# A change to a kernel

A Trainium2 kernel in raw Bass for eight cores. Each change is traced through the code before it is run; then its result is given, and at the end why.

## The inputs

From the reference program:

~~~python
kernel_name = 'mk_adj_resnorm_d2_adj_256_ad6de9'
~~~

The reference program's inputs, by name, type and shape, before any split over the cores:

~~~text
x: float32 [16, 1024, 256]
adj: float32 [16, 1024, 1024]
L0_gnn_W1: float32 [5, 256, 512]
L0_gnn_b1: float32 [5, 512]
L0_gnn_W2: float32 [5, 512, 256]
L0_gnn_b2: float32 [5, 256]
L0_gnn_fusion_w: float32 [5]
L1_gnn_w_se: float32 [3, 256]
L1_gnn_b_se: float32 [3]
L1_gnn_conv1_w: float32 [256, 256, 1]
L1_gnn_bn1_g: float32 [256]
L1_gnn_bn1_b: float32 [256]
L1_gnn_bn1_m: float32 [256]
L1_gnn_bn1_v: float32 [256]
L1_gnn_conv2_w: float32 [256, 256, 17]
L1_gnn_bn2_g: float32 [256]
L1_gnn_bn2_b: float32 [256]
L1_gnn_bn2_m: float32 [256]
L1_gnn_bn2_v: float32 [256]
L1_gnn_w_msg: float32 [256, 256]
L1_gnn_b_msg: float32 [256]
L1_gnn_w_ih: float32 [768, 512]
L1_gnn_b_ih: float32 [768]
L1_gnn_w_hh: float32 [768, 256]
L1_gnn_b_hh: float32 [768]
~~~

## The kernel

This version passes the check below. Parts that the changes do not touch are left out, as marked.

~~~python
from contextlib import ExitStack
import numpy as np
import concourse.bass as bass
from concourse import mybir
P = 128
NCORES = 8
NB, N, D = 16, 1024, 256
B = NB // NCORES
DC = D // P
NT = N // P
H2 = N // 2
DH = 512
HC = DH // P
GROUPS = [list(range(25)), [0, 1, 2, 3, 4, 5, 6, 7, 8], [0, 9, 10, 11, 12, 13, 14],
          [6, 7, 8, 12, 13, 14], [3, 4, 5, 9, 10, 11]]
NG = len(GROUPS)
GN = 25
GP = 32
GR = B * GP
# ... lines 20 to 37 left out
    def sem(self, name):
        return self.ctx.enter_context(self.nc.semaphore(f"{self.tag}_{name}"))
class Region:
    def __init__(self, nc, start, size):
        self.nc, self.end, self.limit = nc, start, start + size
    def sb(self, name, shape, dt=F32):
        at = self.end
        self.end += -(-4 * int(np.prod(shape[1:])) // 32) * 32
        assert self.end <= self.limit, (name, self.end - self.limit)
        return self.nc.alloc_sbuf_tensor_at(name, shape, dt, offset=at)
class Shared:
    pass
def products(nc, out, pairs, start=True, stop=True):
    last = None
    steps = [(a, b) for ah, al, bh, bl in pairs for a, b in ((ah, bh), (ah, bl), (al, bh))]
    for k, (a, b) in enumerate(steps):
        last = nc.tensor.matmul(out, a, b, start=start and k == 0, stop=stop and k == len(steps) - 1)
    return last
def whole_program(nc, t):
    with ExitStack() as ctx:
        m = Space(nc, ctx, "f")
        TAP_BYTES = 4 * DC * NPAIR * D
        STREAM_BYTES = 4 * 2 * DC * 2 * PQ
        SLOTS = 3
        at = [-(-nc.sbuf_base // 32) * 32]
        def region(size):
            at[0] += size
            return Region(nc, at[0] - size, size)
        f = Shared()
        x_place = region(2 * 4 * B * DC * N)
        xhi = f.xhi = x_place.sb("xhi", [P, B, DC, N], F32R)
        xlo = f.xlo = x_place.sb("xlo", [P, B, DC, N], F32R)
        pair_place = region(TAP_BYTES)
        pairs = Region(nc, pair_place.end, TAP_BYTES).sb("pairs", [P, DC, NPAIR, D])
        y = f.y = Region(nc, pair_place.end, TAP_BYTES).sb("y", [P, DC, B, N])
        f.ylo = pair_place.sb("ylo", [P, DC, B, N], F32R)
        w2_place = Region(nc, pair_place.end - 4 * DC * B * N, TAP_BYTES)
        f.even, f.odd = region(TAP_BYTES), region(TAP_BYTES)
        even = Region(nc, f.even.end, TAP_BYTES).sb("even", [P, DC, NPAIR, D])
        odd = Region(nc, f.odd.end, TAP_BYTES).sb("odd", [P, DC, NPAIR, D])
        f.taps = region(4 * 4 * DC * 3 * D)
        taps_place = Region(nc, f.taps.end, 4 * 4 * DC * 3 * D)
        whi = taps_place.sb("whi", [P, 2, DC * 3, D], F32R)
        wlo = taps_place.sb("wlo", [P, 2, DC * 3, D], F32R)
        f.h = region(4 * 2 * DC * 4 * HQ)
        h4 = Region(nc, f.h.end, 4 * 2 * DC * 4 * HQ).sb("h4", [P, 2 * DC, 4, HQ])
        early_at = at[0]
        f.p = region(STREAM_BYTES)
        Pt = Region(nc, f.p.end, STREAM_BYTES).sb("Pt", [P, 2 * DC, 2, PQ])
        f.stream_hi = [region(STREAM_BYTES) for _k in range(SLOTS)]
        f.stream_lo = [region(STREAM_BYTES) for _k in range(SLOTS)]
        Dhi = Region(nc, f.stream_hi[0].end, SLOTS * STREAM_BYTES).sb("Dhi", [P, SLOTS, 2 * DC, 2, PQ], F32R)
        Dt = Region(nc, f.stream_lo[0].end, SLOTS * STREAM_BYTES).sb("Dt", [P, SLOTS, 2 * DC, 2, PQ])
        Dlo = Region(nc, f.stream_lo[0].end, SLOTS * STREAM_BYTES).sb("Dlo", [P, SLOTS, 2 * DC, 2, PQ], F32R)
        f.sums = region(2 * 4 * DC * 2 * H2)
        sums_place = Region(nc, f.sums.end, 2 * 4 * DC * 2 * H2)
        M0 = sums_place.sb("M0", [P, DC, 2, H2])
        Y0 = sums_place.sb("Y0", [P, DC, 2, H2])
        g = Region(nc, early_at, f.sums.end - early_at)
        x1 = Region(nc, f.sums.end, 4 * B * NT * D).sb("x1", [P, B, NT, D])
        w1 = g.sb("w1", [P, NG, DC, DH])
        w2 = [(g if k == 0 else w2_place).sb(f"w2_{k}", [P, HC, D])[:, :, :] for k in range(NG)]
        x0T = g.sb("x0T", [P, DC, GR])
        small = g.sb("small", [GR, 2 * NG * GR + GR + 2 * NG])
        gmask, geye = [small[:, k * NG * GR:(k + 1) * NG * GR].rearrange("p (g n) -> p g n", g=NG) for k in range(2)]
        adj0, member, fw = [small[:, 2 * NG * GR + a:2 * NG * GR + b] for a, b in (
            (0, GR), (GR, GR + NG), (GR + NG, GR + 2 * NG))]
# ... lines 105 to 118 stand in the diff
        w1_place = Region(nc, f.taps.end + 4 * DC * 3 * D, 4 * DC * 3 * D)
        w1stage = w1_place.sb("w1stage", [P, DC, D])
        w1hi = w1_place.sb("w1hi", [P, DC, D], F32R)
        w1lo = w1_place.sb("w1lo", [P, DC, D], F32R)
        stats = g.sb("stats", [P, B, NT, 6])
        mv = g.sb("mv", [P, B, NT, 2])
        mark = g.sb("mark", [P, 1])
        veps, rstd, negmean, offset = [g.sb(n, [P, B, NT]) for n in ("veps", "rstd", "negmean", "offset")]
        f.spare = region(nc.sbuf_usable_end // 32 * 32 - at[0])
        ident = f.spare.sb("ident", [P, P])
        bn = f.spare.sb("bn", [P, 2, 4, DC])
        bnp = f.spare.sb("bnp", [P, 2, DC])
        scale = f.spare.sb("scale", [P, 2, DC])
        shift = f.spare.sb("shift", [P, 2, DC])
        minus_scale = f.spare.sb("minus_scale", [P, DC])
        half = f.half = f.spare.sb("half", [P, B * NT])
        pY = [m.bank(f"pY{k}") for k in range(4)]
        pT = [m.bank(f"pT{k}") for k in range(2)]
        pH = [m.bank(f"pH{k}") for k in range(2)]
        ld = m.sem("x0T_loaded")
        gl = m.sem("group_constants_loaded")
        il = m.sem("ident_loaded")
        x_ld = [m.sem(f"x_loaded{k}") for k in range(4)]
        cl = m.sem("conv_constants_loaded")
        w1l = [m.sem(f"w1_loaded{k}") for k in range(NG)]
        w2l = [m.sem(f"w2_loaded{k}") for k in range(NG)]
        b1l = m.sem("b1_loaded")
        b2l = m.sem("b2_loaded")
        wl = m.sem("taps_loaded")
        x_st = m.sem("x1_stored")
        hset = m.sem("half_set")
        pads = m.sem("pads_zeroed")
        dve = m.sem("dve_chain")
        pw = m.sem("degree_powered")
# ... lines 153 to 158 stand in the diff
        gr = m.sem("group_bank_read")
        om = m.sem("group_out_multiplied")
        orr = m.sem("group_out_read")
        ar = m.sem("group_out_weighted")
        fr_g = m.sem("group_fused")
        bst = m.sem("bn_stats_done")
        bag = m.sem("mean_var_done")
        fadd = m.sem("fused_added")
        vep = m.sem("var_eps_done")
        rst = m.sem("rstd_done")
        x1r = m.sem("x1_ready")
        xt = m.sem("x1_transposed")
        xhr = m.sem("x1T_hi_ready")
        xlr = m.sem("x1T_lo_ready")
        cw = m.sem("conv1_weights_split")
        c1 = m.sem("conv1_multiplied")
        hr = m.sem("h_ready")
        chain = m.sem("bn_chain")
        pows = m.sem("bn_powered")
        gs0 = m.sem("first_pairs_summed")
        gs = m.sem("pairs_summed")
        outer_r = m.sem("outer_taps_summed")
        mid_r = m.sem("inner_taps_ready")
        ts = m.sem("taps_summed_by_dma")
        yb = m.sem("y_begun")
        wh = m.sem("tap_hi_ready")
        wo = m.sem("tap_lo_ready")
        pr = m.sem("P_ready")
        dr0 = m.sem("D_first_half_ready")
        dr = m.sem("D_ready")
        dh = m.sem("D_hi_ready")
        dl = m.sem("D_lo_ready")
        c2 = m.sem("conv2_multiplied")
        mr0 = m.sem("M_first_ready")
        sr = m.sem("sums_ready")
        yi = m.sem("y_set")
        ya = m.sem("y_added")
        PS = (1, 0, 2)
        SUMS = [(c, j, 3 * a + max(0, k - 1)) for a, c in enumerate(PS) for k, j in enumerate((0, 3, 1, 2))]
        NS, ND = len(SUMS), 9
        ADDS = {0: (0,), 3: (1,), 1: (0, 1), 2: (0, 1)}
        START = {j: [(0, 0), (1, 1), (0, 3)] for j in (0, 1, 2)} | {3: [(1, 0), (0, 2), (1, 3)]}
        LAST_USE = [max(n for n, sm in enumerate(SUMS) if sm[2] == k) for k in range(ND)]
        OPS = [(n, odd, co) for n, sm in enumerate(SUMS) if n > 1 for odd in ADDS[sm[1]] for co in range(DC)]
        OPS_TO = [sum(o[0] <= n for o in OPS) for n in range(NS)]
        STREAM_AT = {LAST_USE[k - SLOTS] + 1: k for k in range(SLOTS, ND)}
        DW = PQ - 1
        PHASES = [((0,), range(4, 8)), ((1,), range(4, 8)), ((0, 1), range(1, 4)), ((0, 1), range(0, 1))]
        PHASE_TILES = [[(b, k) for b in bs for k in ks] for bs, ks in PHASES]
        TILES_TO = [sum(len(p) for p in PHASE_TILES[:n + 1]) for n in range(len(PHASES))]
        UNITS = [((0,), range(4, 8), 4), ((1,), range(4, 8), 8), ((0,), range(1, 4), 11), ((1,), range(1, 4), 14),
                 ((0, 1), range(0, 1), 16)]
        NU = len(UNITS)
        X1_STORES = 16 * sum(len(u[0]) for u in UNITS)
        def span(e):
            bs, ks, _n = UNITS[e]
            return slice(bs[0], bs[-1] + 1), slice(ks[0] * P, (ks[-1] + 1) * P)
        def part_of(bank, e):
            bs, ks, _n = UNITS[e]
            return bank[:, 0:len(bs) * len(ks) * P].rearrange("p (b w) -> p b w", b=len(bs))
        def taps(c, i):
            if c == 1:
                return pairs[:].rearrange("p c k n -> p (c k) n")[:, i::3, :]
            return (even, odd)[c // 2][:].rearrange("p c k n -> p (c k) n")[:, i::3, :]
        def tap_source(n):
            c, j, _k = SUMS[n]
            return taps(c, {0: 0, 3: 2, 1: 2 if n < 4 else 0, 2: 1}[j]), j in (1, 2)
        FILLS = [(w[0], int(w[1])) for w in "U0 U1 T0 U2 U3 U4 H0 H1 S0 H2 S1 O0 H3 S2 O1 H4 S3 O2 S4 O3 O4".split()]
        ACT_FILLS = [w for w in FILLS if w[0] in "UHS"]
        def bank_of(step, k):
            return pY[FILLS.index((step, k)) % 4]
        def x_bank(e, ci):
            return pY[ci] if e in (2, 4) else pT[ci]
        def h_bank(e, c):
            return pY[2 + c] if e % 2 else pH[c]
        def all_groups(x):
            return x[:, :].unsqueeze(2).to_broadcast([GR, NG, GR])
        f.NS, f.ND, f.pY, f.pT, f.pH = NS, ND, pY, pT, pH
        f.taps_split, f.multiplied, f.streams, f.y_added, f.y_summed, f.Y_SUMS = wo, c2, dr, ya, sr, OPS_TO[NS - 1]
        nodes_sync, nodes_gpsimd, nodes_scalar, nodes_vector, nodes_tensor = nodes_stage(nc, t, m, f)
        with nc.Block() as block:
            @block.sync
            def _(sp):
                def load_x(e):
                    q, nh = e % 2, 1 - e // 2
                    sp.dma_start(x1[:, q, 4 * nh:4 * nh + 4, :], t["x"][q][:, 4 * nh:4 * nh + 4, :]).then_inc(x_ld[e], 16)
                sp.dma_start(x0T[:], t["l0_xT"]).then_inc(ld, 16)
                for k in range(NG):
                    sp.dma_start(w1[:, k], t["l0_w1"][:, k]).then_inc(w1l[k], 16)
                    if k == 0:
                        sp.dma_start(small[:], t["l0_small"]).then_inc(gl, 16)
                load_x(0)
                sp.dma_start(w1stage[:], t["conv1_w"]).then_inc(cl, 16)
                sp.dma_start(bn[:], t["bn"]).then_inc(cl, 16)
                for k in range(NG):
                    sp.dma_start(w2[k], t["l0_w2"][:, k]).then_inc(w2l[k], 16)
                    if k == 0:
                        sp.dma_start(b2[:], t["l0_b2"]).then_inc(b2l, 16)
                for e in range(1, 4):
                    load_x(e)
                for i in range(DC):
                    sp.dma_start(even[:, i, :, :], t["conv2_w"][:, i, 0::2, :]).then_inc(wl, 16)
                    sp.dma_start(odd[:, i, 0:TAPS // 2, :], t["conv2_w"][:, i, 1::2, :]).then_inc(wl, 16)
                nodes_early, nodes_late = nodes_sync(sp)
                nodes_early()
                for bs, ks, ready in UNITS:
                    sp.wait_ge(x1r, ready)
                    for b in bs:
                        at = slice(ks[0], ks[-1] + 1)
                        sp.dma_start(t["x1"][b][:, at, :], x1[:, b, at, :]).then_inc(x_st, 16)
                sp.wait_ge(x_st, X1_STORES)
                nodes_late()
            @block.gpsimd
            def _(pool):
                nc.gpsimd.memset(ghalf[:, :], -0.5).then_inc(hset, 1)
                nc.gpsimd.memset(half[:, :], -0.5).then_inc(hset, 1)
                nc.gpsimd.memset(odd[:, :, NPAIR - 1, :], 0.0).then_inc(pads, 1)
                nc.gpsimd.memset(h4[:, :, :, 0:PAD // 4], 0.0).then_inc(pads, 1)
                nc.gpsimd.memset(h4[:, :, :, (PAD + N) // 4:HQ], 0.0).then_inc(pads, 1)
                pool.wait_ge(hset, 2)
                def rstd_of(ph):
                    bs, ks = PHASES[ph]
                    at = (slice(None), slice(bs[0], bs[-1] + 1), slice(ks[0], ks[-1] + 1))
                    pool.wait_ge(vep, 2 * ph + 2)
                    h = half[:, 0:len(bs) * len(ks)].rearrange("p (b k) -> p b k", b=len(bs))
                    nc.gpsimd.tensor_tensor(rstd[at], veps[at], h, ALU.pow).then_inc(rst, 1)
                    pool.wait_ge(rst, 2 * ph + 1)
                    nc.gpsimd.tensor_tensor(offset[at], negmean[at], rstd[at], ALU.mult).then_inc(rst, 1)
                def sum_taps(a):
                    c = PS[a]
                    pool.wait_ge(wo, 4 * a + 1)
                    pool.dma_start(taps(c, 0), taps(c, 1), accum_op=ALU.add).then_inc(ts, 16)
                    pool.wait_ge(ts, 32 * a - 16)
                    pool.dma_start(taps(c, 0), taps(c, 2), accum_op=ALU.add).then_inc(ts, 16)
                nodes_early, nodes_late = nodes_gpsimd(pool)
                pool.wait_ge(dve, 5)
                nc.gpsimd.tensor_tensor(dpow[:, :], dsafe[:, :], ghalf[:, :], ALU.pow).then_inc(pw, 1)
                rstd_of(0)
                pool.wait_ge(chain, 1)
                nc.gpsimd.tensor_tensor(bnp[:].rearrange("p a c -> p (a c)"), scale[:].rearrange("p a c -> p (a c)"),
                                        half[:, 0:2 * DC], ALU.pow).then_inc(pows, 1)
                for ph in range(1, 4):
                    rstd_of(ph)
                sum_taps(1)
                for co in range(DC):
                    for b in range(B):
                        pool.wait_ge(yb, B * co + b + 1)
                        pool.dma_start(y[:, co, b, :], xlo[:, b, co, :].bitcast(F32), accum_op=ALU.add).then_inc(yi, 16)
                sum_taps(2)
                nodes_early()
                nodes_late()
            @block.scalar
            def _(act):
                def taps_high(n):
                    src, inner = tap_source(n)
                    if n == 1:
                        act.wait_ge(gs, 1)
                        act.wait_ge(wh, 1)
                    if n >= 2:
                        act.wait_ge(c2, DC * (n - 1))
                    if inner and n < 4:
                        act.wait_ge(mid_r, n - 1)
                    elif inner and n % 4 == 2:
                        act.wait_ge(ts, 32 * (n // 4))
                    elif inner:
                        act.wait_ge(mid_r, 2 + n // 4)
                    nc.scalar.activation(whi[:, n % 2], src, ACT.Copy, scale=0.5 if inner else 1.0).then_inc(wh, 1)
                def scale_x(ph):
                    act.wait_ge(rst, 2 * ph + 2)
                    for b, k in PHASE_TILES[ph]:
                        nc.scalar.activation(x1[:, b, k, :], x1[:, b, k, :], ACT.Identity, scale=rstd[:, b, k:k + 1],
                                             bias=offset[:, b, k:k + 1]).then_inc(x1r, 1)
                def high_x(e):
                    bs, cols = span(e)
                    for ci in range(DC):
                        act.wait_ge(xt, DC * e + ci + 1)
                        nc.scalar.copy(xhi[:, bs, ci, cols], part_of(x_bank(e, ci), e)).then_inc(xhr, 1)
                def relu_h(e):
                    bs, cols = span(e)
                    at = slice((PAD + cols.start) // 4, (PAD + cols.stop) // 4)
                    for c in range(DC):
                        if e == 0:
                            act.wait_ge(chain, 4)
                        act.wait_ge(c1, DC * e + c + 1)
                        nc.scalar.activation(h4[:, 2 * c + bs.start:2 * c + bs.stop, :, at],
                                             part_of(h_bank(e, c), e).rearrange("p b (w r) -> p b r w", r=4), ACT.Relu,
                                             scale=scale[:, 0, c:c + 1], bias=shift[:, 0, c:c + 1]).then_inc(hr, 1)
                def await_fill(step, k):
# ... lines 347 to 353 stand in the diff
                        ins = nc.scalar.activation(hT[:, k, e, :], bank[:, e * GR:(e + 1) * GR], ACT.Relu,
# ... lines 355 to 361 stand in the diff
                    if k >= 3:
                        act.wait_ge(fr_g, k - 1)
                    out = fused if k == 0 else act2[:, k % 2]
                    nc.scalar.activation(out[:, :, :], pre[:, k % 2], ACT.Relu, scale=wmem[0:GP, k:k + 1]).then_inc(ar, 1)
                def high_d(k):
                    a = k % SLOTS
                    for i in range(DC):
                        if k == 0 and i == 0:
                            act.wait_ge(dr0, 1)
                        else:
                            act.wait_ge(dr, k + 1)
                        ch = slice(2 * i, 2 * i + 2)
                        nc.scalar.copy(Dhi[:, a, ch, :, 0:DW], Dt[:, a, ch, :, 0:DW]).then_inc(dh, 1)
                def first_sums(n):
                    if n == 0:
                        act.wait_ge(x_st, X1_STORES)
                    for co in range(DC):
                        act.wait_ge(c2, DC * n + co + 1)
                        nc.scalar.activation(M0[:, co, n, :], pY[2 * (n % 2) + co][:, :], ACT.Copy,
                                             scale=1.0 - 2 * n).then_inc(mr0, 1)
                def begin_y(co, b):
                    if co == b == 0:
                        act.wait_ge(wo, 4)
                    nc.scalar.activation(y[:, co, b, :], xhi[:, b, co, :].bitcast(F32), ACT.Identity,
                                         bias=shift[:, 1, co:co + 1]).then_inc(yb, 1)
                (nodes_early, bias_s, hi_rows, exps, hi_msg, hi_A, weights_high, first_gate_weights,
                 nodes_late) = nodes_scalar(act)
                act.dma_start(ident[:], t["ident"]).then_inc(il, 16)
                act.dma_start(b1[:], t["l0_b1"]).then_inc(b1l, 16)
                act.wait_ge(wm, 1)
                nc.scalar.activation(wexp[:, :], fw, ACT.Exp, bias=wmax[:, :], accum_out=wsum[:, :]).then_inc(we, 1)
                act.wait_ge(b1l, 16)
                for step, k in ACT_FILLS:
                    read_group[step](k)
                    if step == "S" and k >= 2:
                        weight_out(k - 2)
                    if (step, k) == ("U", 4):
                        act.wait_ge(cl, 32)
                        nc.scalar.copy(w1hi[:], w1stage[:]).then_inc(cw, 1)
                    if (step, k) == ("H", 0):
                        scale_x(0)
                    if (step, k) == ("H", 4):
                        scale_x(1)
                    if (step, k) == ("S", 3):
                        high_x(0)
                high_x(1)
                weight_out(3)
                weight_out(4)
                scale_x(2)
                relu_h(0)
                high_x(2)
                scale_x(3)
                high_x(3)
                relu_h(1)
                high_x(4)
                relu_h(2)
                relu_h(3)
                relu_h(4)
                high_d(0)
                taps_high(1)
                for k in range(1, SLOTS):
                    high_d(k)
                for n in range(NS):
                    if n in (1, 2):
                        first_sums(n - 1)
                    if n == NS - 2:
# ... lines 428 to 453 left out
            def _(v):
# ... lines 455 to 489 left out
                def bias_out(k):
# ... lines 491 to 493 left out
                    nc.vector.tensor_tensor(pre[:, k % 2], bank_of("O", k)[0:GP, :].rearrange("p (b d) -> p b d", b=B),
# ... lines 495 to 502 left out
                def sum_pairs(i):
                    nc.vector.tensor_tensor(taps(1, i), taps(0, i), taps(2, i), ALU.add).then_inc(gs, 1)
                def outer_taps(a):
# ... lines 506 to 509 left out
                    nc.vector.tensor_tensor(taps(c, 0), taps(c, 0), taps(c, 2), ALU.add).then_inc(outer_r, 1)
# ... lines 511 to 517 left out
                def inner_difference(a):
                    c = PS[a]
                    v.wait_ge(ts, 32 * a)
                    nc.vector.scalar_tensor_tensor(taps(c, 1), taps(c, 1), -2.0, taps(c, 0), ALU.mult, ALU.add).then_inc(mid_r, 1)
                def inner_taps(a, minus):
# ... lines 523 to 528 left out
                    nc.vector.tensor_tensor(taps(c, 1 if minus else 2), taps(c, 0), taps(c, 1),
# ... lines 530 to 537 left out
                        nc.vector.tensor_tensor(wlo[:, n % 2], src, whi[:, n % 2].bitcast(F32), ALU.subtract).then_inc(wo, 1)
                def stream(k):
                    c, j, a = PS[k // 3], k % 3, k % SLOTS
                    to = Dt[:, a]
                    if j == 0 and c == 0:
                        nc.vector.tensor_tensor(Pt[:, :, :, :], h4[:, :, 0::2, 0:PQ], h4[:, :, 1::2, 0:PQ], ALU.subtract).then_inc(pr, 1)
                        v.wait_ge(pr, 1)
                    if j == 0 and c == 2:
                        v.wait_ge(dr, 6)
                        nc.vector.tensor_tensor(Pt[:, :, 0, :], h4[:, :, 2, 0:PQ], h4[:, :, 1, 0:PQ], ALU.subtract).then_inc(pr, 1)
                        nc.vector.tensor_tensor(Pt[:, :, 1, :], h4[:, :, 0, 1:PQ + 1], h4[:, :, 3, 0:PQ], ALU.subtract).then_inc(pr, 1)
                        v.wait_ge(pr, 3)
                    S = h4[:, :, 1::2, :] if c == 1 else Pt[:, :, :, :]
                    lo, hi = slice(0, DW), slice(1, DW + 1)
                    if k >= SLOTS:
                        v.wait_ge(c2, DC * (LAST_USE[k - SLOTS] + 1))
                    if k == 0:
                        for i in range(DC):
                            v.wait_ge(hr, DC * (NU - 1) + i + 1)
                            ch = slice(2 * i, 2 * i + 2)
                            nc.vector.tensor_tensor(to[:, ch, :, lo], S[:, ch, :, lo], S[:, ch, :, hi],
                                                    ALU.subtract).then_inc((dr0, dr)[i], 1)
                        low_d(0)
                    elif j == 0:
                        nc.vector.tensor_tensor(to[:, :, :, lo], S[:, :, :, lo], S[:, :, :, hi], ALU.subtract).then_inc(dr, 1)
                    elif j == 1:
                        nc.vector.tensor_tensor(to[:, :, 0, lo], S[:, :, 1, lo], S[:, :, 0, hi], ALU.add)
                        nc.vector.tensor_tensor(to[:, :, 1, lo], S[:, :, 0, hi], S[:, :, 1, hi], ALU.add).then_inc(dr, 1)
                    else:
                        nc.vector.tensor_tensor(to[:, :, 0, lo], S[:, :, 0, hi], S[:, :, 1, lo], ALU.subtract)
                        nc.vector.tensor_tensor(to[:, :, 1, lo], S[:, :, 1, hi], S[:, :, 0, hi], ALU.subtract).then_inc(dr, 1)
                def y_part(co, p, odd):
                    return y[:, co, :, :].rearrange("p b (w r) -> p b w r", r=4)[:, :, :, 2 * odd + p]
                def sums(n, ops=slice(None)):
                    c, j, _k = SUMS[n]
                    if n == 2:
                        v.wait_ge(mr0, 2 * DC)
                    if c == 2:
                        v.wait_ge(ya, DC)
                    to = Y0 if c == 0 else M0
                    for odd, co in [(odd, co) for odd in ADDS[j] for co in range(DC)][ops]:
                        at = OPS.index((n, odd, co))
                        v.wait_ge(c2, DC * n + co + 1)
                        if at > 1:
                            v.wait_ge(sr, at - 1)
                        minus = j == 3 or (j == 2 and odd)
                        bank = pY[2 * (n % 2) + co][:, :]
                        if c == 2:
                            view = y_part(co, 1, odd)
                            nc.vector.scalar_tensor_tensor(
                                view, bank.rearrange("p (b w) -> p b w", b=B),
                                minus_scale[:, co:co + 1] if minus else scale[:, 1, co:co + 1], view,
                                ALU.mult, ALU.add).then_inc(sr, 1)
                            continue
                        so_far = M0 if c == 0 and j in (0, 3) else to
                        nc.vector.tensor_tensor(to[:, co, odd, :], so_far[:, co, odd, :], bank,
                                                ALU.subtract if minus else ALU.add).then_inc(sr, 1)
                def add_up(p, co):
                    v.wait_ge(yi, 16 * B * DC)
                    v.wait_ge(sr, OPS_TO[7 if p == 0 else 3])
                    for odd in range(2):
                        view = y_part(co, p, odd)
                        ins = nc.vector.scalar_tensor_tensor(
                            view, (Y0, M0)[p][:, co, odd, :].rearrange("p (b w) -> p b w", b=B), scale[:, 1, co:co + 1], view,
                            ALU.mult, ALU.add)
                    ins.then_inc(ya, 1)
# ... lines 604 to 609 stand in the diff
                link(nc.vector.tensor_reduce(deg[:, :], A[:], axis=AX, op=ALU.add))
                link(nc.vector.tensor_scalar(deg0[:, :], deg[:, :], 0.0, None, ALU.is_equal))
                link(nc.vector.tensor_tensor(dsafe[:, :], deg[:, :], deg0[:, :], ALU.add))
                link(nc.vector.tensor_scalar(dhave[:, :], deg0[:, :], -1.0, 1.0, ALU.mult, ALU.add))
                link(nc.vector.tensor_reduce(wrec[:, :], fw, axis=AX, op=ALU.max))
                nc.vector.tensor_scalar(wmax[:, :], wrec[:, :], -1.0, None, ALU.mult).then_inc(wm, 1)
                v.wait_ge(pw, 1)
# ... lines 617 to 623 stand in the diff
                link(nc.vector.tensor_scalar(wsm[:, :], wexp[:, :], wrec[:, :], None, ALU.mult))
                link(nc.vector.tensor_tensor(wmem[:, :], wsm[:, :], member, ALU.mult))
                v.wait_ge(x_ld[0], 16)
                norm(0)
                bn_coefficients()
                v.wait_ge(cw, 1)
                nc.vector.tensor_tensor(w1lo[:], w1stage[:], w1hi[:].bitcast(F32), ALU.subtract).then_inc(cw, 1)
                v.wait_ge(b2l, 16)
                for k in range(NG):
                    bias_out(k)
                    if k:
                        add_out(k - 1)
                    if k == 0:
                        v.wait_ge(x_ld[1], 16)
                        norm(1)
                    if k == 1:
                        for e in (2, 3):
                            v.wait_ge(x_ld[e], 16)
                        norm(2)
                    if k == 2:
                        low_x(0)
                low_x(1)
                add_out(NG - 1)
                v.wait_ge(fr_g, NG - 1)
                nc.vector.tensor_tensor(x1[0:GN, :, 0, :], x1[0:GN, :, 0, :], fused[0:GN], ALU.add).then_inc(fadd, 1)
                v.wait_ge(fadd, 1)
                norm(3)
                v.wait_ge(wl, 32 * DC)
                v.wait_ge(gm, len(ACT_FILLS))
                nc.vector.tensor_tensor(taps(1, 0), taps(0, 0), taps(2, 0), ALU.add).then_inc(gs0, 1)
                low_x(2)
                low_x(3)
                v.wait_ge(gs0, 1)
                nc.vector.tensor_copy(whi[:, 0], tap_source(0)[0]).then_inc(wh, 1)
                low_x(4)
                taps_low(0)
                v.wait_ge(pads, 3)
                stream(0)
                sum_pairs(2)
                v.wait_ge(gs, 1)
                taps_low(1)
                sum_pairs(1)
                outer_taps(0)
                v.wait_ge(gs, 2)
                for k in range(1, SLOTS):
                    stream(k)
                for k in range(1, SLOTS):
                    low_d(k)
                inner_taps(0, 0)
                inner_taps(0, 1)
                for n in range(NS):
                    if n > 2:
                        sums(n - 1)
                    if n in (7, 8):
                        add_up(1, n - 7)
                    if n == NS - 2:
                        operands(0, 0)
                    if 1 <= n < NS - 1:
                        taps_low(n + 1)
                    if n == NS - 3:
                        square_s(0)
                    if n in STREAM_AT:
                        stream(STREAM_AT[n])
                    if n in STREAM_AT:
                        low_d(STREAM_AT[n])
# ... lines 689 to 692 left out
                    if n == NS - 2:
                        operands(0, 1)
                    if n >= NS - 2:
                        add_up(0, n - NS + 2)
                low_msg(0, 0)
                mask(0, 0)
                low_msg(0, 1)
                mask(0, 1)
                low_msg(0, 2)
                mask(0, 2)
                for k in range(3, NT // 2 + 1):
                    low_msg(0, k)
                for n in first_gate_weights:
                    weights_low(n)
                nodes_late(last_sums)
            @block.tensor
            def _(pe):
                def transposes(e):
                    bs, ks, ready = UNITS[e]
                    pe.wait_ge(x1r, ready)
                    for ci in range(DC):
                        if e == 2:
                            pe.wait_ge(orr, NG)
                        elif e:
                            pe.wait_ge(xlr, DC * max(0, e - 2) + ci + 1)
                        for at, (b, k) in enumerate((b, k) for b in bs for k in ks):
                            ins = nc.tensor.transpose(x_bank(e, ci)[:, at * P:(at + 1) * P],
                                                      x1[:, b, k, ci * P:(ci + 1) * P], ident[:, :])
                        ins.then_inc(xt, 1)
                def conv1(e):
                    bs, cols = span(e)
                    pe.wait_ge(cw, 2)
                    pe.wait_ge(xlr, DC * e + DC)
                    for c in range(DC):
                        if e == 1:
                            pe.wait_ge(orr, NG)
                        if e > 1:
                            pe.wait_ge(hr, DC * (e - 2) + c + 1)
                        cs = slice(c * P, (c + 1) * P)
                        products(nc, part_of(h_bank(e, c), e), [
                            (w1hi[:, i, cs], w1lo[:, i, cs], xhi[:, bs, i, cols], xlo[:, bs, i, cols])
                            for i in range(DC)]).then_inc(c1, 1)
                def await_read(step, k):
                    if step == "T":
                        pe.wait_ge(nt, 1)
                    elif step == "O":
                        pe.wait_ge(orr, k + 1)
                    else:
                        pe.wait_ge(gr, ACT_FILLS.index((step, k)) + 1)
                def bank_free(step, k):
                    fill = FILLS.index((step, k))
                    if fill >= 4:
                        await_read(*FILLS[fill - 4])
                def transpose_adj(k):
                    pe.wait_ge(il, 16)
                    pe.wait_ge(an, 1)
                    for k in range(NG):
                        ins = nc.tensor.transpose(bank_of("T", 0)[0:GR, k * GR:(k + 1) * GR], A[:, k, :], ident[0:GR, 0:GR])
                    ins.then_inc(tr, 1)
                def project(k):
                    pe.wait_ge(w1l[k], 16)
                    bank_free("U", k)
                    for c in range(DC):
                        ins = nc.tensor.matmul(bank_of("U", k)[0:GR, :], x0T[:, c, :], w1[:, k, c, :],
                                               start=c == 0, stop=c == DC - 1)
# ... lines 758 to 763 stand in the diff
                        ins = nc.tensor.matmul(bank_of("H", k)[:, e * GR:(e + 1) * GR], sup1[:, k, e * P:(e + 1) * P],
                                               nadjT[:, k, :], start=True, stop=True)
                    ins.then_inc(gm, 1)
                def support(k):
                    pe.wait_ge(w2l[k], 16)
                    await_read("H", k)
                    bank_free("S", k)
                    for e in range(HC):
                        ins = nc.tensor.matmul(bank_of("S", k)[0:GR, 0:D], hT[:, k, e, :], w2[k][:, e, :],
                                               start=e == 0, stop=e == HC - 1)
                    ins.then_inc(gm, 1)
                def group_out(k):
                    await_read("S", k)
                    bank_free("O", k)
                    for b in range(B):
                        ins = nc.tensor.matmul(bank_of("O", k)[0:GP, b * D:(b + 1) * D], nadjT[:, k, b * GP:(b + 1) * GP],
                                               sup2[:, k, :], start=True, stop=True)
                    ins.then_inc(om, 1)
                def conv2(n):
                    c, j, k = SUMS[n]
                    a = k % SLOTS
                    pe.wait_ge(wo, n + 1)
                    if n in (2, 3):
                        pe.wait_ge(mr0, DC * (n - 1))
                    elif n >= 4:
                        pe.wait_ge(sr, OPS_TO[n - 2])
                    for ci in range(DC):
                        if n == NS - 1 and ci == 1:
                            dist(0, 2)
                            for pair in range(2, 4):
                                multiply_msg(0, pair)
                        pe.wait_ge(dl, DC * k + ci + 1)
                        for co in range(DC):
                            steps = []
                            for L in range(3):
                                if (c, j, L) == (2, 3, 2):
                                    continue
                                par, at = START[j][L]
                                cols = [d[:, a, 2 * ci:2 * ci + 2, par, at:at + H2 // 2] for d in (Dhi, Dlo)]
                                cs = slice(co * P, (co + 1) * P)
                                steps.append((whi[:, n % 2, 3 * ci + L, cs], wlo[:, n % 2, 3 * ci + L, cs], cols[0], cols[1]))
                            ins = products(nc, pY[2 * (n % 2) + co][:, :].rearrange("p (b w) -> p b w", b=B), steps,
                                           start=ci == 0, stop=ci == DC - 1)
                            if ci == DC - 1:
                                ins.then_inc(c2, 1)
                pe.wait_ge(ld, 16)
                fill = {"U": project, "T": transpose_adj, "H": hidden, "S": support, "O": group_out}
                for step, k in FILLS:
                    fill[step](k)
                    if (step, k) == ("H", 4):
                        transposes(0)
                    if (step, k) == ("O", 3):
                        transposes(1)
                conv1(0)
                conv1(1)
                transposes(2)
                transposes(3)
                conv1(2)
                transposes(4)
                conv1(3)
                conv1(4)
                multiply_s, multiply_rows, dist, multiply_msg, nodes_late = nodes_tensor(pe)
                for n in range(NS):
                    if n == NS - 3:
                        multiply_s(0)
                    if n == NS - 2:
# ... lines 830 to 837 left out
def nodes_stage(nc, t, m, f):
# ... lines 839 to 855 left out
    wmstg = Region(nc, f.spare.end, 2048).sb("wmstg", [P, DC, D])
# ... lines 857 to 874 left out
    stage_c = Region(nc, f.stream_lo[1].end, 2 * 4 * W3)
    mhi = f.stream_lo[1].sb("mhi", [P, 2, DC, H2], F32R)
    stage_a = Region(nc, f.stream_hi[1].end, 2 * 4 * W3)
    chi = f.stream_hi[1].sb("chi", [P, 2, DC, H2], F32R)
    stage_b = Region(nc, f.stream_hi[2].end, 2 * 4 * W3)
# ... lines 880 to 883 left out
    wihh = f.taps.sb("wihh", [P, XK, 3 * D], F32R)
    wihl = f.taps.sb("wihl", [P, XK, 3 * D], F32R)
# ... lines 886 to 1062 left out
    def scalar(act):
        def weights_high(n):
            _s, place, hi, _l = WTS[n]
            act.wait_ge(wl[n], 16)
            nc.scalar.copy(hi, place).then_inc(wh, 1)
# ... lines 1068 to 1076 left out
        def hi_rows(b, h):
# ... lines 1078 to 1080 left out
            nc.scalar.copy(vhi[:, :].bitcast(F32R), pP[h][0:LR, :]).then_inc(vh_r, 1)
# ... lines 1082 to 1094 left out
        def hi_A(b, n):
# ... lines 1096 to 1102 left out
            nc.scalar.copy(Ahi[:, n % 3], E[:, n % 4]).then_inc(ah_r, 1)
# ... lines 1104 to 1111 left out
        def hi_n(b, h):
# ... lines 1113 to 1115 left out
            for c in range(DC):
                nc.scalar.copy(mhi[:, h, c, :], pN[c][:, :]).then_inc(nh_r, 1)
# ... lines 1118 to 1446 left out
def constants():
    gmask = np.zeros((GR, NG, GR), np.float32)
    geye = np.zeros((GR, NG, GR), np.float32)
    member = np.zeros((GR, NG), np.float32)
# ... lines 1451 to 1470 left out
def layout(i, c):
# ... lines 1472 to 1482 left out
    w_se = np.concatenate([i["L1_gnn_w_se"].T] * 4, axis=1)
    b_se = np.concatenate([i["L1_gnn_b_se"]] * 4)
    return {
        "x": np.ascontiguousarray(x.reshape(B, NT, P, D).transpose(0, 2, 1, 3)),
        "adjT": np.ascontiguousarray(adj.transpose(0, 2, 1).reshape(B, NT, P, N).transpose(0, 2, 1, 3)),
        "l0_xT": np.ascontiguousarray(l0_x.reshape(GR, DC, P).transpose(2, 1, 0)),
        "l0_small": np.concatenate([c["l0_gmask"].reshape(GR, -1), c["l0_geye"].reshape(GR, -1), l0_adj.reshape(GR, GR),
                                    c["l0_member"], rep(i["L0_gnn_fusion_w"], GR)], axis=1),
        "l0_w1": np.ascontiguousarray(i["L0_gnn_W1"].reshape(NG, DC, P, DH).transpose(2, 0, 1, 3)),
        "l0_w2": np.ascontiguousarray(i["L0_gnn_W2"].reshape(NG, HC, P, D).transpose(2, 0, 1, 3)),
        "l0_b1": np.ascontiguousarray(i["L0_gnn_b1"].reshape(NG, HC, P).transpose(2, 0, 1)),
        "l0_b2": rep(i["L0_gnn_b2"], GP),
        "conv1_w": parts(i["L1_gnn_conv1_w"][:, :, 0].T),
        "conv2_w": np.ascontiguousarray(i["L1_gnn_conv2_w"].transpose(1, 2, 0).reshape(DC, P, TAPS, D).transpose(1, 0, 2, 3)),
        "bn": np.ascontiguousarray(bn.transpose(3, 0, 1, 2)),
        "w_ih": parts(i["L1_gnn_w_ih"].T), "w_hh": parts(i["L1_gnn_w_hh"].T), "w_msg": parts(i["L1_gnn_w_msg"].T),
# ... lines 1499 to 1506 left out
    for core in range(NCORES):
# ... lines 1508 to 1518 left out
~~~

## The check

Each version is built for the chip and then run in the instruction-level simulator with its race detector on. The run must end, and the outputs must be finite and agree with the reference within bounds. A version can fail by a data race, a semaphore race, a deadlock, NaN or inf, wrong values, a read of memory that it has not written, or a refusal by the build. The simulator fills memory that was never written with NaN and refuses most reads of bytes that still belong to an earlier tile.

## Change 1, to the kernel above

~~~diff
--- before.py
+++ after.py
@@ -105,14 +105,14 @@
         b1 = g.sb("b1", [P, NG, HC])
         b2 = g.sb("b2", [GP, NG, D])
         A = g.sb("A", [GR, NG, GR])
-        nadjT = g.sb("nadjT", [GR, NG, GR])
+        nadjT = g.sb("nadjT", [P, NG, GR])
         deg, deg0, dsafe, dpow, dhave, dinv, ghalf = [g.sb(n, [GR, NG]) for n in (
             "deg", "deg0", "dsafe", "dpow", "dhave", "dinv", "ghalf")]
         wmax, wsum, wrec = [g.sb(n, [GR, 1]) for n in ("wmax", "wsum", "wrec")]
         wexp, wsm, wmem = [g.sb(n, [GR, NG]) for n in ("wexp", "wsm", "wmem")]
-        sup1 = g.sb("sup1", [GR, NG, DH])
+        sup1 = g.sb("sup1", [P, NG, DH])
         hT = Region(nc, f.taps.end + 3 * 4 * DC * 3 * D, 4 * DC * 3 * D).sb("hT", [P, NG, HC, GR])
-        sup2 = Region(nc, f.taps.end + 2 * 4 * DC * 3 * D, 4 * DC * 3 * D).sb("sup2", [GR, NG, D])
+        sup2 = Region(nc, f.taps.end + 2 * 4 * DC * 3 * D, 4 * DC * 3 * D).sb("sup2", [P, NG, D])
         pre = g.sb("pre", [GP, 2, B, D])
         act2 = g.sb("act2", [GP, 2, B, D])
         fused = g.sb("fused", [GP, B, D])
@@ -153,6 +153,7 @@
         an = m.sem("adj_rows_normed")
         tr = m.sem("adj_transposed")
         nt = m.sem("nadjT_ready")
+        zr = m.sem("group_rows_zeroed")
         wm = m.sem("fusion_max")
         we = m.sem("fusion_exp")
         gm = m.sem("group_multiplied")
@@ -347,7 +348,7 @@
                     act.wait_ge(gm, ACT_FILLS.index((step, k)) + 1)
                     return bank_of(step, k)
                 def read_sup1(k):
-                    nc.scalar.copy(sup1[:, k, :], await_fill("U", k)[0:GR, :]).then_inc(gr, 1)
+                    nc.scalar.copy(sup1[0:GR, k, :], await_fill("U", k)[0:GR, :]).then_inc(gr, 1)
                 def relu_group(k):
                     bank = await_fill("H", k)
                     for e in range(HC):
@@ -355,7 +356,7 @@
                                                    bias=b1[:, k, e:e + 1])
                     ins.then_inc(gr, 1)
                 def read_sup2(k):
-                    nc.scalar.copy(sup2[:, k, :], await_fill("S", k)[0:GR, 0:D]).then_inc(gr, 1)
+                    nc.scalar.copy(sup2[0:GR, k, :], await_fill("S", k)[0:GR, 0:D]).then_inc(gr, 1)
                 read_group = {"U": read_sup1, "H": relu_group, "S": read_sup2}
                 def weight_out(k):
                     act.wait_ge(orr, k + 1)
@@ -604,6 +605,8 @@
                 def last_sums(n):
                     if n < 4:
                         sums(NS - 1, slice(n, n + 1))
+                for padded in (sup1, nadjT, sup2):
+                    nc.vector.memset(padded[GR:P], 0.0).then_inc(zr, 1)
                 v.wait_ge(gl, 16)
                 link(nc.vector.tensor_tensor(A[:], adj0.unsqueeze(1).to_broadcast([GR, NG, GR]), gmask, ALU.mult))
                 link(nc.vector.tensor_tensor(A[:], A[:], geye, ALU.add))
@@ -617,7 +620,7 @@
                 link(nc.vector.tensor_tensor(dinv[:, :], dpow[:, :], dhave[:, :], ALU.mult))
                 nc.vector.tensor_tensor(A[:], A[:], all_groups(dinv), ALU.mult).then_inc(an, 1)
                 v.wait_ge(tr, 1)
-                nc.vector.tensor_tensor(nadjT[:], bank_of("T", 0)[0:GR, 0:NG * GR].rearrange("p (g n) -> p g n", g=NG),
+                nc.vector.tensor_tensor(nadjT[0:GR], bank_of("T", 0)[0:GR, 0:NG * GR].rearrange("p (g n) -> p g n", g=NG),
                                         all_groups(dinv), ALU.mult).then_inc(nt, 1)
                 v.wait_ge(we, 1)
                 link(nc.vector.reciprocal(wrec[:, :], wsum[:, :]))
@@ -758,6 +761,8 @@
                     ins.then_inc(gm, 1)
                 def hidden(k):
                     pe.wait_ge(nt, 1)
+                    if k == 0:
+                        pe.wait_ge(zr, 3)
                     await_read("U", k)
                     bank_free("H", k)
                     for e in range(HC):
~~~

### Trace

1. The hunks, in order.
   - Allocations: `nadjT` and `sup1` (in `g`) and `sup2` (in the taps area) go from GR rows to P rows. The later dims are unchanged.
   - Semaphores: `zr` ("group_rows_zeroed") is new.
   - `read_sup1`: ACT writes `sup1[0:GR, k, :]` where it wrote `sup1[:, k, :]`.
   - `read_sup2`: the same for `sup2[0:GR, k, :]`.
   - Vector, before `v.wait_ge(gl, 16)`: three memsets over `padded[GR:P]`, each adding 1 to `zr`.
   - Vector, after `tr`: the product goes to `nadjT[0:GR]`.
   - `hidden(k)`: for k == 0 the PE also waits `zr` 3.

2. Sizes. GR = B * GP = 2 * 32 = 64 and P = 128, so the new rows are 64..127. `Region.sb` charges `4 * prod(shape[1:])`, which has no partition count in it. `nadjT` stays at 5*64*4 = 1280 bytes, `sup1` at 5*512*4 = 10240 and `sup2` at 5*256*4 = 5120. No later offset in `g` moves, and the space total is unchanged.

3. Which reads widen without being edited? `hidden` reads `sup1[:, k, e * P:(e + 1) * P]` as stationary and `nadjT[:, k, :]` as moving. Both now have 128 rows, so K = 128 on both sides. The output is `bank_of("H", k)[:, e*GR:(e+1)*GR]`, 128 partitions by 64 columns, as before. `group_out` reads `nadjT[:, k, b*GP:(b+1)*GP]`, 128 rows by 32, and `sup2[:, k, :]`, 128 rows by 256. K = 128 on both, M = 32, and the output is `[0:GP, b*D:(b+1)*D]`. The two operands agree in each matmul. The only 64-row partners were these three buffers, and all three grew together. `support` contracts over `hT` and `w2`, both 128-row already. `transpose_adj` reads `A`, still GR rows, with `ident[0:GR, 0:GR]`, so it is untouched.

4. Are the writes still shaped right? `await_fill("U", k)[0:GR, :]` is [64, 512] into `sup1[0:GR, k, :]`, also [64, 512]. `await_fill("S", k)[0:GR, 0:D]` is [64, 256] into `sup2[0:GR, k, :]`. The nadjT product is [64, 5, 64] from the bank and from `all_groups(dinv)`, which broadcasts to [GR, NG, GR], into `nadjT[0:GR]`. A leftover `[:]` on 128 rows would have been a mismatch, but each of the three visible writers is narrowed.

5. Who writes rows 64..127 before the PE reads them? `for padded in (sup1, nadjT, sup2): nc.vector.memset(padded[GR:P], 0.0).then_inc(zr, 1)` covers all columns of all groups: 5*512, 5*64 and 5*256 elements per partition. The operand starts at partition 64, a quadrant boundary, spans 64 partitions, and is fp32 in SBUF. VectorE may write SBUF, so this is legal. `fused[0:GN]` shows the same one-index form on a three-dim buffer.

6. Does the PE wait before the first such read? FILLS runs U0 U1 T0 U2 U3 U4 H0 and so on.
   - U0..U4 and T0 write PSUM from x0T, w1 and A, and touch none of the three buffers as inputs.
   - H0 is the first reader: `pe.wait_ge(nt, 1)`, `pe.wait_ge(zr, 3)`, `await_read("U", 0)`. Three increments exist in total, so 3 means that every memset has finished.
   - H1..H4 and O0..O4 follow H0 on the PE queue, and the wait held that queue before H0. The first read of `sup2` is O0, after `await_read("S", 0)`, so its rows 0..63 are in place too.
   - O4, the last reader, waits `gr` for S4, which is entry 15 of ACT_FILLS. That covers rows 0..63 of group 4, and `zr` covers the rest.

7. Can `zr` be met by other increments? It has one producer engine, one wait and no clear, and the wait asks for the whole count. No semaphore race arises. Can the wait hang? The memsets stand first in the visible vector order with no wait of their own. Vector's next wait is `gl`, fed by a DMA. Nothing that feeds the memsets depends on the PE. It closes.

8. Does the widening collide in SBUF with something that lived beside the old 64-row tiles? In `g`, allocations are consecutive byte ranges, so no other `g` tensor has these columns on any partition. `sup2` starts at taps + 2*6144 = 12288 and ends at 17408. `hT` starts at 18432 and `w1stage`/`w1hi`/`w1lo` occupy 6144..12288. The three are disjoint.

9. What of later tenants? `whi` takes taps + 0..12288 and `wlo` 12288..24576, so `wlo[:, 0]` covers `sup2`. It is written by vector in `taps_low(0)`, which comes after `bias_out(4)`, `add_out(4)` and `v.wait_ge(fr_g, NG - 1)`. The body of `bias_out` is partly left out, but it reads the bank that `group_out(4)` fills, and `orr` reaches 5 only after it; ACT's `weight_out(4)` waits `orr` 5. A matmul that produced that bank has finished reading `sup2` on every row, since one instruction reads 64 or 128 rows alike.

10. `g` is overlaid by `Pt`, `Dt`, `Dhi` and `Dlo`. `stream(0)` first writes `Dt`, after `taps_low(0)` on the same vector queue, hence after the group outputs were consumed. Full-partition writers already had to respect rows 0..63 of the same columns, and the same PE instructions now read rows 64..127, so the old order covers them. Rows 64..127 have one new party, the memset itself. It ended before H0, and every overlay write is downstream of the group outputs, which are downstream of H0. The write-after-write is ordered.

11. Could anything write those rows before or beside the memsets? At the start, SP loads x0T, w1, small, x1, w1stage, bn, w2, b2 and the even/odd taps. Of these only w1stage and `g` members lie nearby, at disjoint offsets. Pool's first memsets go to ghalf, half, odd and h4. `w2[1..4]` sit in `w2_place`, in the pair area. The nodes stage's placements are partly left out, and its `wihh` over `f.taps` belongs to a weight load whose wait is not printed. That load had to follow `whi` use in any case.

12. Memset against ACT's `sup1[0:GR, 0, :]`: nothing orders them, but partitions 0..63 and 64..127 are disjoint. `nadjT[0:GR]` is also disjoint from its memset.

13. Neighbours on vector: the memsets do not use `link`, so `dve` still counts 5 at `dsafe`, which matches `pool.wait_ge(dve, 5)`. A memset has no input, so the two-input quadrant hang of the Trainium skill's VectorE page has no first member here. The next vector instruction reads adj0 and gmask, not the zeroed rows.

14. Values and banks: the added terms are 0.0 * 0.0 on 64 rows, since both operands are zeroed, and leave each finite sum alone. `start`/`stop` flags and output columns are as before, so the PSUM picture does not change. One more semaphore is drawn from the 256 on the core, of which some are reserved. The visible stage names about seventy; the nodes stage's list is left out, so that total cannot be formed.

15. Weighing: no fault was found. The riskiest new access is the PE's read of `sup1[64:128]` and `nadjT[64:128]` in `hidden(0)`, closed by `pe.wait_ge(zr, 3)`. The same line closes `sup2` for O0. What remains open is the unseen semaphore total and the unseen nodes placements. The forecast is that the version passes.

Verdict before the run: it passes the check (chance of passing: 94 in 100).

### Result

The version passed the check. It also gave the right result on a Trainium2 chip.

## Why change 1 passed

A near version failed with a data race:

~~~text
RaceCondition: Serialization hazard (Pool instruction with Q7 core 4 writing SBUF partitions 64-79 then Pool instruction with Q7 core 0 writing SBUF partitions 64-79): the earlier instruction is Pool instruction #6 and engine Pool is only synchronized with Pool instructions through #4 when the current instruction issues; two Q7 cores both reading, or both writing, the same 16 SBUF partitions at the same time can corrupt data and hang the Pool engine (seen on trn2 hardware). Make the Pool engine wait for the earlier instruction's completion before it issues the current one.
Earlier instruction:
[cut]
~~~

From that version to this one:

~~~diff
--- before.py
+++ after.py
@@ -274,6 +274,4 @@
                 nc.gpsimd.memset(ghalf[:, :], -0.5).then_inc(hset, 1)
                 nc.gpsimd.memset(half[:, :], -0.5).then_inc(hset, 1)
-                for padded in (sup1, nadjT, sup2):
-                    nc.gpsimd.memset(padded[GR:P], 0.0).then_inc(zr, 1)
                 nc.gpsimd.memset(odd[:, :, NPAIR - 1, :], 0.0).then_inc(pads, 1)
                 nc.gpsimd.memset(h4[:, :, :, 0:PAD // 4], 0.0).then_inc(pads, 1)
@@ -608,4 +606,6 @@
                     if n < 4:
                         sums(NS - 1, slice(n, n + 1))
+                for padded in (sup1, nadjT, sup2):
+                    nc.vector.memset(padded[GR:P], 0.0).then_inc(zr, 1)
                 v.wait_ge(gl, 16)
                 link(nc.vector.tensor_tensor(A[:], adj0.unsqueeze(1).to_broadcast([GR, NG, GR]), gmask, ALU.mult))
~~~

The change makes `hidden` and `group_out` contract over 128 rows. The first risk is that rows 64 to 127 of `sup1`, `nadjT` and `sup2` are read unwritten. `pe.wait_ge(zr, 3)` before H0 closes this, since the three memsets give exactly three increments and H0 precedes every other reader on the PE queue.

The second risk is the engine that does the zeroing. The near version put `nc.gpsimd.memset(padded[GR:P], 0.0)` straight after `memset(half[:, :], -0.5)`. Pool cores are counted from the operand's start partition. `half` starts at 0, so core 4 writes partitions 64 to 79; `padded` starts at 64, so core 0 writes the same partitions. `pool.wait_ge(hset, 2)` stands later, so Pool had not waited between them. The earlier instruction is `half`: the message gives core 4 first, and `ghalf` has only 64 rows. The later one is likely `sup1`, the first of the three.

That rule comes from the message. The GPSIMD page supports its base: consecutive Pool instructions are no barrier between cores. Here `nc.vector.memset` does the zeroing on another engine, and the Pool memsets left at the start all begin at partition 0, so each core keeps its own rows. This version also gave the right result on a chip.

The trace in hindsight. The forecast was right. Steps 5 and 6 decided it: the memsets cover 5*512, 5*64 and 5*256 elements on rows 64 to 127, and `zr` 3 precedes H0. Recounted and agreeing: `gr` 15 for S4, `sup2` at 12288 to 17408, `dve` 5, and seventy printed semaphores. One clause is false. Step 12 says that nothing orders the memset against ACT's write of `sup1[0:GR, 0, :]`, but ACT passes `act.wait_ge(wm, 1)` first, and Vector gives `wm` after the memsets on its own queue. The step's conclusion stands, since the rows are disjoint as well.

Step 11 lists the Pool memsets and step 13 the Vector neighbours, but neither asks what the choice of engine avoids. Steps 9 and 10 rest partly on the left-out bodies of `bias_out` and `add_out`, step 11 on unseen placements in the nodes stage, and step 13 on the unprinted `link`. The pass settles the semaphore total for the build and shows no checker fault from those placements.

To carry over. When padding rows are zeroed from a nonzero start partition, check which engine does it: on Pool, the cores are counted from that start, so a neighbouring Pool instruction that starts at partition 0 and writes the same partitions needs a completion wait or an explicit drain between them. Also check that the first widened reader waits for all the zeroing.
